# Retuning the per-period schedule: which A units run as whole fp32 matmuls, and how the embedding gathers of chunk 1 are batched

A Trainium2 kernel in raw Bass, reviewed for correctness before it was run.

## The reference

~~~python
import numpy as np
import jax
import jax.numpy as jnp
def _softmax(x, axis=-1):
    return jax.nn.softmax(x, axis=axis)
def _gelu(x):
    return jax.nn.gelu(x, approximate=True)
def _silu(x):
    return jax.nn.silu(x)
def _sigmoid(x):
    return jax.nn.sigmoid(x)
def _layernorm(x, axis=-1, eps=1e-05):
    m = jnp.mean(x, axis=axis, keepdims=True)
    v = jnp.var(x, axis=axis, keepdims=True)
    return (x - m) / jnp.sqrt(v + eps)
def _scatter_add(tgt, idx, src, axis=0):
    return tgt.at[idx].add(src)
def _segment_sum(src, seg, n):
    return jax.ops.segment_sum(src, seg, n)
kernel_name = 'mk_dlrm_tower_d1_rec_r8_466c62'
def setup_inputs(seed: int=0):
    np.random.seed(seed)
    _w = jnp.asarray
    def _rec_inputs():
        import jax
        import jax.numpy as jnp
        _tk = jax.random.key(seed)
        dense_ctx = jax.random.normal(jax.random.fold_in(_tk, 190), (512, 16), jnp.float32)
        ids = jnp.stack([jax.random.randint(jax.random.fold_in(_tk, 200 + f), (512,), 0, v, jnp.int32) for f, v in enumerate([125000, 125000, 125000, 1000, 12500, 12500, 1250, 12500, 1250, 1000, 1000, 1000, 12500, 1250, 1250, 1250, 1000, 12500, 12500, 12500, 1250, 1250, 1250, 1250, 1000, 1250, 1250, 1000, 1000, 1250, 1250, 1250])], axis=1)
        tbl_0 = 0.05 * jax.random.normal(jax.random.fold_in(_tk, 500 + 0), (125000, 64), jnp.float32)
        tbl_1 = 0.05 * jax.random.normal(jax.random.fold_in(_tk, 500 + 1), (125000, 64), jnp.float32)
        tbl_2 = 0.05 * jax.random.normal(jax.random.fold_in(_tk, 500 + 2), (125000, 64), jnp.float32)
        tbl_3 = 0.05 * jax.random.normal(jax.random.fold_in(_tk, 500 + 3), (1000, 64), jnp.float32)
        tbl_4 = 0.05 * jax.random.normal(jax.random.fold_in(_tk, 500 + 4), (12500, 64), jnp.float32)
        tbl_5 = 0.05 * jax.random.normal(jax.random.fold_in(_tk, 500 + 5), (12500, 64), jnp.float32)
        tbl_6 = 0.05 * jax.random.normal(jax.random.fold_in(_tk, 500 + 6), (1250, 64), jnp.float32)
        tbl_7 = 0.05 * jax.random.normal(jax.random.fold_in(_tk, 500 + 7), (12500, 64), jnp.float32)
        tbl_8 = 0.05 * jax.random.normal(jax.random.fold_in(_tk, 500 + 8), (1250, 64), jnp.float32)
        tbl_9 = 0.05 * jax.random.normal(jax.random.fold_in(_tk, 500 + 9), (1000, 64), jnp.float32)
        tbl_10 = 0.05 * jax.random.normal(jax.random.fold_in(_tk, 500 + 10), (1000, 64), jnp.float32)
        tbl_11 = 0.05 * jax.random.normal(jax.random.fold_in(_tk, 500 + 11), (1000, 64), jnp.float32)
        tbl_12 = 0.05 * jax.random.normal(jax.random.fold_in(_tk, 500 + 12), (12500, 64), jnp.float32)
        tbl_13 = 0.05 * jax.random.normal(jax.random.fold_in(_tk, 500 + 13), (1250, 64), jnp.float32)
        tbl_14 = 0.05 * jax.random.normal(jax.random.fold_in(_tk, 500 + 14), (1250, 64), jnp.float32)
        tbl_15 = 0.05 * jax.random.normal(jax.random.fold_in(_tk, 500 + 15), (1250, 64), jnp.float32)
        tbl_16 = 0.05 * jax.random.normal(jax.random.fold_in(_tk, 500 + 16), (1000, 64), jnp.float32)
        tbl_17 = 0.05 * jax.random.normal(jax.random.fold_in(_tk, 500 + 17), (12500, 64), jnp.float32)
        tbl_18 = 0.05 * jax.random.normal(jax.random.fold_in(_tk, 500 + 18), (12500, 64), jnp.float32)
        tbl_19 = 0.05 * jax.random.normal(jax.random.fold_in(_tk, 500 + 19), (12500, 64), jnp.float32)
        tbl_20 = 0.05 * jax.random.normal(jax.random.fold_in(_tk, 500 + 20), (1250, 64), jnp.float32)
        tbl_21 = 0.05 * jax.random.normal(jax.random.fold_in(_tk, 500 + 21), (1250, 64), jnp.float32)
        tbl_22 = 0.05 * jax.random.normal(jax.random.fold_in(_tk, 500 + 22), (1250, 64), jnp.float32)
        tbl_23 = 0.05 * jax.random.normal(jax.random.fold_in(_tk, 500 + 23), (1250, 64), jnp.float32)
        tbl_24 = 0.05 * jax.random.normal(jax.random.fold_in(_tk, 500 + 24), (1000, 64), jnp.float32)
        tbl_25 = 0.05 * jax.random.normal(jax.random.fold_in(_tk, 500 + 25), (1250, 64), jnp.float32)
        tbl_26 = 0.05 * jax.random.normal(jax.random.fold_in(_tk, 500 + 26), (1250, 64), jnp.float32)
        tbl_27 = 0.05 * jax.random.normal(jax.random.fold_in(_tk, 500 + 27), (1000, 64), jnp.float32)
        tbl_28 = 0.05 * jax.random.normal(jax.random.fold_in(_tk, 500 + 28), (1000, 64), jnp.float32)
        tbl_29 = 0.05 * jax.random.normal(jax.random.fold_in(_tk, 500 + 29), (1250, 64), jnp.float32)
        tbl_30 = 0.05 * jax.random.normal(jax.random.fold_in(_tk, 500 + 30), (1250, 64), jnp.float32)
        tbl_31 = 0.05 * jax.random.normal(jax.random.fold_in(_tk, 500 + 31), (1250, 64), jnp.float32)
        _rk = jax.random.fold_in(_tk, 7)
        W_top1 = 0.0693375 * jax.random.normal(jax.random.fold_in(_tk, 801), (208, 512), jnp.float32)
        W_top2 = 0.0441942 * jax.random.normal(jax.random.fold_in(_tk, 802), (512, 256), jnp.float32)
        W_top3 = 0.0625 * jax.random.normal(jax.random.fold_in(_tk, 803), (256, 1), jnp.float32)
        b_top1 = jnp.zeros((512,), jnp.float32)
        b_top2 = jnp.zeros((256,), jnp.float32)
        return (dense_ctx, ids, tbl_0, tbl_1, tbl_2, tbl_3, tbl_4, tbl_5, tbl_6, tbl_7, tbl_8, tbl_9, tbl_10, tbl_11, tbl_12, tbl_13, tbl_14, tbl_15, tbl_16, tbl_17, tbl_18, tbl_19, tbl_20, tbl_21, tbl_22, tbl_23, tbl_24, tbl_25, tbl_26, tbl_27, tbl_28, tbl_29, tbl_30, tbl_31, W_top1, b_top1, W_top2, b_top2, W_top3)
    dense_ctx, ids, tbl_0, tbl_1, tbl_2, tbl_3, tbl_4, tbl_5, tbl_6, tbl_7, tbl_8, tbl_9, tbl_10, tbl_11, tbl_12, tbl_13, tbl_14, tbl_15, tbl_16, tbl_17, tbl_18, tbl_19, tbl_20, tbl_21, tbl_22, tbl_23, tbl_24, tbl_25, tbl_26, tbl_27, tbl_28, tbl_29, tbl_30, tbl_31, W_top1, b_top1, W_top2, b_top2, W_top3 = _rec_inputs()
    def _L0_rec_setup():
        import jax, jax.numpy as jnp
        import numpy as np
        FIELD = 32
        DIM = 64
        LAYER_SIZE = (128, 128)
        def _cin(x, weights, biases):
            B, F, D = x.shape
            hidden = x
            finals = []
            n_layers = len(weights)
            for i, (w, b) in enumerate(zip(weights, biases)):
                size = w.shape[0]
                z = jnp.einsum('bhd,bfd->bhfd', hidden, x).reshape(B, hidden.shape[1] * F, D)
                y = jnp.einsum('bcd,oc->bod', z, w) + b[None, :, None]
                y = jax.nn.relu(y)
                if i != n_layers - 1:
                    hidden, direct = (y[:, :size // 2, :], y[:, size // 2:, :])
                else:
                    direct = y
                finals.append(direct)
            return jnp.concatenate(finals, axis=1).sum(-1)
        key = jax.random.key(seed)
        ks = jax.random.split(key, 5)
        B = 512
        x = jax.random.normal(ks[0], (B, FIELD, DIM), dtype=jnp.float32)
        field_nums = [FIELD]
        params = {}
        for i, size in enumerate(LAYER_SIZE):
            in_ch = field_nums[-1] * field_nums[0]
            fan = 1.0 / np.sqrt(in_ch)
            params[f'w{i}'] = jax.random.uniform(ks[1 + 2 * i % 4], (size, in_ch), minval=-fan, maxval=fan, dtype=jnp.float32)
            params[f'b{i}'] = jax.random.uniform(ks[2 + 2 * i % 4], (size,), minval=-fan, maxval=fan, dtype=jnp.float32)
            field_nums.append(size // 2)
        return {'cin_inputs': x, 'w0': params['w0'], 'b0': params['b0'], 'w1': params['w1'], 'b1': params['b1']}
    _L0_rec_all = _L0_rec_setup()
    _L0_rec_in = {k: v for k, v in _L0_rec_all.items() if k in ('w0', 'b0', 'w1', 'b1')}
    del _L0_rec_all
    return {'dense_ctx': dense_ctx, 'ids': ids, 'tbl_0': tbl_0, 'tbl_1': tbl_1, 'tbl_2': tbl_2, 'tbl_3': tbl_3, 'tbl_4': tbl_4, 'tbl_5': tbl_5, 'tbl_6': tbl_6, 'tbl_7': tbl_7, 'tbl_8': tbl_8, 'tbl_9': tbl_9, 'tbl_10': tbl_10, 'tbl_11': tbl_11, 'tbl_12': tbl_12, 'tbl_13': tbl_13, 'tbl_14': tbl_14, 'tbl_15': tbl_15, 'tbl_16': tbl_16, 'tbl_17': tbl_17, 'tbl_18': tbl_18, 'tbl_19': tbl_19, 'tbl_20': tbl_20, 'tbl_21': tbl_21, 'tbl_22': tbl_22, 'tbl_23': tbl_23, 'tbl_24': tbl_24, 'tbl_25': tbl_25, 'tbl_26': tbl_26, 'tbl_27': tbl_27, 'tbl_28': tbl_28, 'tbl_29': tbl_29, 'tbl_30': tbl_30, 'tbl_31': tbl_31, 'W_top1': W_top1, 'b_top1': b_top1, 'W_top2': W_top2, 'b_top2': b_top2, 'W_top3': W_top3, 'L0_rec_w0': _L0_rec_in['w0'], 'L0_rec_b0': _L0_rec_in['b0'], 'L0_rec_w1': _L0_rec_in['w1'], 'L0_rec_b1': _L0_rec_in['b1']}
def reference(dense_ctx, ids, tbl_0, tbl_1, tbl_2, tbl_3, tbl_4, tbl_5, tbl_6, tbl_7, tbl_8, tbl_9, tbl_10, tbl_11, tbl_12, tbl_13, tbl_14, tbl_15, tbl_16, tbl_17, tbl_18, tbl_19, tbl_20, tbl_21, tbl_22, tbl_23, tbl_24, tbl_25, tbl_26, tbl_27, tbl_28, tbl_29, tbl_30, tbl_31, W_top1, b_top1, W_top2, b_top2, W_top3, L0_rec_w0, L0_rec_b0, L0_rec_w1, L0_rec_b1):
    import jax
    import jax.numpy as jnp
    def _L0_rec_ref(cin_inputs, w0, b0, w1, b1):
        import jax, jax.numpy as jnp
        import numpy as np
        FIELD = 32
        DIM = 64
        LAYER_SIZE = (128, 128)
        def _cin(x, weights, biases):
            B, F, D = x.shape
            hidden = x
            finals = []
            n_layers = len(weights)
            for i, (w, b) in enumerate(zip(weights, biases)):
                size = w.shape[0]
                z = jnp.einsum('bhd,bfd->bhfd', hidden, x).reshape(B, hidden.shape[1] * F, D)
                y = jnp.einsum('bcd,oc->bod', z, w) + b[None, :, None]
                y = jax.nn.relu(y)
                if i != n_layers - 1:
                    hidden, direct = (y[:, :size // 2, :], y[:, size // 2:, :])
                else:
                    direct = y
                finals.append(direct)
            return jnp.concatenate(finals, axis=1).sum(-1)
        return _cin(cin_inputs, [w0, w1], [b0, b1])
    e = jnp.stack([tbl_0[ids[:, 0]], tbl_1[ids[:, 1]], tbl_2[ids[:, 2]], tbl_3[ids[:, 3]], tbl_4[ids[:, 4]], tbl_5[ids[:, 5]], tbl_6[ids[:, 6]], tbl_7[ids[:, 7]], tbl_8[ids[:, 8]], tbl_9[ids[:, 9]], tbl_10[ids[:, 10]], tbl_11[ids[:, 11]], tbl_12[ids[:, 12]], tbl_13[ids[:, 13]], tbl_14[ids[:, 14]], tbl_15[ids[:, 15]], tbl_16[ids[:, 16]], tbl_17[ids[:, 17]], tbl_18[ids[:, 18]], tbl_19[ids[:, 19]], tbl_20[ids[:, 20]], tbl_21[ids[:, 21]], tbl_22[ids[:, 22]], tbl_23[ids[:, 23]], tbl_24[ids[:, 24]], tbl_25[ids[:, 25]], tbl_26[ids[:, 26]], tbl_27[ids[:, 27]], tbl_28[ids[:, 28]], tbl_29[ids[:, 29]], tbl_30[ids[:, 30]], tbl_31[ids[:, 31]]], axis=1)
    z = _L0_rec_ref(e, L0_rec_w0, L0_rec_b0, L0_rec_w1, L0_rec_b1)
    z = z.reshape(z.shape[0], -1)
    h = jnp.concatenate([z, dense_ctx], axis=1)
    h = jnp.maximum(h @ W_top1 + b_top1, 0.0)
    h = jnp.maximum(h @ W_top2 + b_top2, 0.0)
    y = h @ W_top3
    return y
_drawn_inputs = setup_inputs
def setup_inputs(seed=0):
    import zlib
    import numpy as np
    out = dict(_drawn_inputs(seed))
    spreads = {'b_top1': (0.0, 0.418), 'b_top2': (0.0, 0.1)}
    factors = {'tbl_0': 8.0,
     'tbl_1': 8.0,
     'tbl_2': 8.0,
     'tbl_3': 8.0,
     'tbl_4': 8.0,
     'tbl_5': 8.0,
     'tbl_6': 8.0,
     'tbl_7': 8.0,
     'tbl_8': 8.0,
     'tbl_9': 8.0,
     'tbl_10': 8.0,
     'tbl_11': 8.0,
     'tbl_12': 8.0,
     'tbl_13': 8.0,
     'tbl_14': 8.0,
     'tbl_15': 8.0,
     'tbl_16': 8.0,
     'tbl_17': 8.0,
     'tbl_18': 8.0,
     'tbl_19': 8.0,
     'tbl_20': 8.0,
     'tbl_21': 8.0,
     'tbl_22': 8.0,
     'tbl_23': 8.0,
     'tbl_24': 8.0,
     'tbl_25': 8.0,
     'tbl_26': 8.0,
     'tbl_27': 8.0,
     'tbl_28': 8.0,
     'tbl_29': 8.0,
     'tbl_30': 8.0,
     'tbl_31': 8.0,
     'L0_rec_w1': 6.603}
    for name, (base, spread) in spreads.items():
        noise = np.random.default_rng([zlib.crc32(name.encode()), seed]).standard_normal(out[name].shape)
        drawn = base * np.exp(spread * noise) if base else spread * noise
        out[name] = jnp.asarray(drawn.astype(out[name].dtype))
    for name, factor in factors.items():
        out[name] = (out[name] * factor).astype(out[name].dtype)
    return out
~~~

## The kernel before

This version deadlocked:

~~~text
DeadlockException: Deadlock detected!
simulate(): machine quiescent with 41 timeline(s) still parked — deadlock:
  core 0 I-1776: parked on SemWait { wait: SyncWait { sync_type: semaphore, id: 129, ant_name: Some("hi"), wait_mode: sem_ge_imm, wait_value: Some(41), wait_reg: None }, receive_overhead_ns: 35 }
  core 0 I-1778: parked on DeviceAcquire { device: Engine { engine: Pool, component: WAIT_STAGE }, role: OTHER, parts: DeviceParts { mask: 65535, mode: 0 } }
  core 0 I-2715: parked on SemWait { wait: SyncWait { sync_type: semaphore, id: 134, ant_name: Some("s_mult"), wait_mode: sem_ge_imm, wait_value: Some(16), wait_reg: None }, receive_overhead_ns: 4 }
  core 0 I-405: parked on SemWait { wait: SyncWait { sync_type: semaphore, id: 109, ant_name: Some("x_stored1"), wait_mode: sem_ge_imm, wait_value: Some(416), wait_reg: None }, receive_overhead_ns: 0 }
  core 0 I-4444: parked on SemWait { wait: SyncWait { sync_type: semaphore, id: 123, ant_name: Some("xd_in1"), wait_mode: sem_ge_imm, wait_value: Some(512), wait_reg: None }, receive_overhead_ns: 11 }
  core 0 I-6480: parked on DeviceAcquire { device: Engine { engine: PE, component: WAIT_STAGE }, role: OTHER, parts: DeviceParts { mask: 65535, mode: 0 } }
  core 0 I-6480: parked on SemWait { wait: SyncWait { sync_type: semaphore, id: 128, ant_name: Some("mult"), wait_mode: sem_ge_imm, wait_value: Some(73), wait_reg: None }, receive_overhead_ns: 29 }
[cut]
~~~

~~~python
from contextlib import ExitStack
import concourse.bass as bass
from concourse import mybir
import numpy as np
F32 = mybir.dt.float32
F32R = mybir.dt.float32r
I32 = mybir.dt.int32
ALU = mybir.AluOpType
ACT = mybir.ActivationFunctionType
AX_X = mybir.AxisListType.X
P = 128
B, F, D = 512, 32, 64
H = 64
NC = B // P
NS = 8
N = NS * D
G = B // NS
GC = P // NS
T = 4
LAST = G - 1
REPEATS = 2
LAYER_2 = "ACBD"
HALF = dict(A=0, C=0, B=1, D=1)
SWAP = dict(A=0, C=1, B=0, D=1)
ZF, ZS = 5, 3
def mode(unit):
    name, g = unit
    if name in "PD" or unit == ("A", 0):
        return "F"
    if g == LAST and name != "A":
        return "F" if name == "B" else "V"
    if name == "A" and g < 13 and g % 6 == 2:
        return "F"
    if name == "C" and g < 45:
        return "V" if g % 3 == 0 else "P"
    return "P"
FIRST_BATCHES = [(0, 0, 12), (0, 12, 12), (0, 24, 6), (0, 30, 2)]
PER_PERIOD = [[3, 2] * 6 + [2], [2] * 16, [2] * 16]
LATER_BATCHES = [(c, sum(PER_PERIOD[c - 1][:i]), n) for c in range(1, NC) for i, n in enumerate(PER_PERIOD[c - 1])]
BATCHES = FIRST_BATCHES + LATER_BATCHES
BATCH_SEMS = 4
STORES = [sum(min(m, REPEATS) for b, _, m in BATCHES if b == c) for c in range(NC)]
def gathered_count(n):
    return 16 * sum(BATCHES[i][2] for i in range(n % BATCH_SEMS, n + 1, BATCH_SEMS))
def batch_of(g):
    return len(FIRST_BATCHES) + g if g < len(LATER_BATCHES) else None
def period(g):
    if g < 0:
        return [("P", 0)]
    return [u for u in [("A", g), ("P", g + 1), ("C", g), ("B", g), ("D", g)] if u[1] < G]
UNITS = [u for g in range(-1, G) for u in period(g)]
WHOLE = [u for u in UNITS if mode(u) == "F"]
SPLIT = [u for u in UNITS if mode(u) != "F"]
LOW = {m: [u for u in SPLIT if mode(u) == m] for m in "PV"}
NTH = {u: i + 1 for i, u in enumerate(UNITS)}
NTH_WHOLE = {u: i + 1 for i, u in enumerate(WHOLE)}
NTH_SPLIT = {u: i + 1 for i, u in enumerate(SPLIT)}
NTH_LOW = {u: i + 1 for m in "PV" for i, u in enumerate(LOW[m])}
WHOLE_NAMES = "PABD"
SPLIT_NAMES = "ACB"
def slot(u):
    return (NTH[u] - 1) % ZF
def split_slot(u):
    return (NTH_SPLIT[u] - 1) % ZS
def closing(g):
    if mode(("B", g)) != "F":
        return ("B", g)
    return ("C", g) if mode(("C", g)) != "F" else ("D", g)
def view(t, offset, dims):
    whole = t[:]
    return bass.AP(tensor=whole.tensor, offset=offset, ap=[list(whole.ap[0])] + [list(d) for d in dims])
def dlrm_tower(nc, dense_ctx, ids, tables, W_top1, b_top1, W_top2, b_top2, W_top3, w0, b0, w1, b1,
               eye, out):
    with ExitStack() as ctx:
        def sb(name, shape, dt=F32):
            return ctx.enter_context(nc.sbuf_tensor(name, shape, dt))
        def ps(name, shape):
            return ctx.enter_context(nc.psum_tensor(name, shape, F32))
        def sem(name):
            return ctx.enter_context(nc.semaphore(name))
        emb = sb("emb", [P, 2, F, D])
        idx = sb("idx", [P, NC, F], I32)
        wh = sb("wh", [P, len(SPLIT_NAMES), T, P], F32R)
        wl = sb("wl", [P, len(SPLIT_NAMES), T, P], F32R)
        wf = sb("wf", [P, len(WHOLE_NAMES), T, P])
        wSf = sb("wSf", [P, P])
        wS = sb("wS", [P, P], F32R)
        ident = sb("ident", [P, P])
        bias0 = sb("bias0", [P, 1])
        bias1 = sb("bias1", [P, 1])
        xs = sb("xs", [P, 3 * T + 2, N])
        zf = sb("zf", [P, ZF, T, N])
        zh = sb("zh", [P, ZS, T, N], F32R)
        zl = sb("zl", [P, ZS, T, N], F32R)
        zS = sb("zS", [P, N], F32R)
        zd = sb("zd", [P, B])
        zsum2 = sb("zsum2", [P, B])
        wt1a = sb("wt1a", [P, B])
        wt1b = sb("wt1b", [P, B])
        wt2 = sb("wt2", [P, 4, 256])
        wt3 = sb("wt3", [P, 2])
        bt1 = sb("bt1", [P, 4])
        bt2 = sb("bt2", [P, 2])
        dense = sb("dense", [P, NC, 16])
        xd = [xs[:, 0:T], xs[:, T:2 * T]]
        xe = xs[:, 2 * T:3 * T]
        x0 = xs[:, 3 * T]
        xt = xs[:, 3 * T + 1]
        xs_flat = xs[:].rearrange("p t n -> p (t n)")
        w0_twice = xs_flat[:, 0:2048]
        w0_ext = xs_flat[:, 2048:4096]
        w1_nat = xs_flat[:, 4096:6144]
        zf_flat = zf[:].rearrange("p a t n -> p (a t n)")
        w1_ext = zf_flat[:, 0:4096]
        sym = zf_flat[:, 4096:4096 + 512]
        sym16 = zf_flat[:, 4608:4608 + 128]
        w1_rot = zf_flat[:, 5120:5120 + 2048]
        emb_flat = emb[:].rearrange("p c f d -> p (c f d)")
        act1 = emb_flat[:, 0:2048].rearrange("p (m n) -> p m n", m=4)
        act2 = emb_flat[:, 2048:3072].rearrange("p (m n) -> p m n", m=2)
        yrow = emb_flat[0:1, 3072:3584]
        py1 = ps("py1", [P, 2, N])
        py2 = ps("py2", [P, 2, N])
        hid = ps("hid", [P, 2, N])
        px0 = ps("px0", [P, N])
        pzS = ps("pzS", [P, N])
        banks = [py1[:, 0], py2[:, 0], py2[:, 1], hid[:, 0], hid[:, 1]]
        top1 = [hid[:, 0], hid[:, 1], px0[:], py1[:, 0]]
        top2 = [pzS[:], py1[:, 1]]
        x_dram = nc.dram_tensor("x_dram", [NC, REPEATS * F, P * D], F32, kind="Internal")
        ids_in, consts_in, cin_in, top_in = sem("ids_in"), sem("consts_in"), sem("cin_in"), sem("top_in")
        gathered = [sem("gathered%d" % i) for i in range(BATCH_SEMS)]
        x_stored = [sem("x_stored%d" % c) for c in range(NC)]
        cleared, w_doubled, w_turned = sem("cleared"), sem("w_doubled"), sem("w_turned")
        w_high, w_low, s_low, dense_turned = sem("w_high"), sem("w_low"), sem("s_low"), sem("dense_turned")
        x0_in, xt_in, xe_in = sem("x0_in"), sem("xt_in"), sem("xe_in")
        xd_in = [sem("xd_in0"), sem("xd_in1")]
        x0_ready = sem("x0_ready")
        x_first = [sem("x_first0"), sem("x_first1")]
        first_half = sem("first_half")
        mult, hi, used_whole, used_split = sem("mult"), sem("hi"), sem("used_whole"), sem("used_split")
        lo = dict(V=sem("lo_v"), P=sem("lo_p"))
        s_mult, s_hi, s_lo = sem("s_mult"), sem("s_hi"), sem("s_lo")
        y1_ready, straight, swapped = sem("y1_ready"), sem("straight"), sem("swapped")
        dir1_ready, dir2_ready = sem("dir1_ready"), sem("dir2_ready")
        sum1_done, sum2_done = sem("sum1_done"), sem("sum2_done")
        top_mm, top_act = sem("top_mm"), sem("top_act")
        y_ready, y_out = sem("y_ready"), sem("y_out")
        def need_low(eng, u):
            eng.wait_ge(lo[mode(u)], NTH_LOW[u])
        def need_used(eng, u):
            if mode(u) == "F":
                eng.wait_ge(used_whole, NTH_WHOLE[u])
            else:
                eng.wait_ge(used_split, NTH_SPLIT[u])
        def rows(k, r):
            return x_dram[k // GC, r:r + 1, N * (k % GC):N * (k % GC) + N]
        def run_of_rows(k, r):
            src = rows(k, r)
            return bass.AP(tensor=src.tensor, offset=src.offset, ap=[[P * D, F], [1, N]])
        def load_x0(eng, k):
            if k % GC == 0:
                eng.wait_ge(x_stored[k // GC], 16 * STORES[k // GC])
            if k >= 1:
                eng.wait_ge(x0_ready, k)
            for j in range(4):
                eng.dma_start(x0[F * j:F * j + F], run_of_rows(k, 0)).then_inc(x0_in, 16)
        def load_xt(eng, k):
            if k >= 1:
                eng.wait_ge(s_mult, k)
            for j in range(4):
                eng.dma_start(xt[F * j:F * j + F], run_of_rows(k, 16)).then_inc(xt_in, 16)
        block = ctx.enter_context(nc.Block())
        @block.sync
        def _(sp):
            sp.dma_start(idx[:], ids.rearrange("(c p) f -> p c f", p=P)).then_inc(ids_in, 16)
            sp.dma_start(ident[:], eye).then_inc(consts_in, 16)
            sp.dma_start(w0_twice[:, 0:1024], w0).then_inc(cin_in, 16)
            sp.dma_start(w0_twice[:, 1024:2048], w0).then_inc(cin_in, 16)
            sp.dma_start(w1_nat, w1).then_inc(cin_in, 16)
            sp.dma_start(bias0[:], b0.rearrange("(p a) -> p a", a=1)).then_inc(consts_in, 16)
            sp.dma_start(bias1[:], b1.rearrange("(p a) -> p a", a=1)).then_inc(consts_in, 16)
            sp.dma_start(wt1a[H:P, :], W_top1[0:H, :]).then_inc(top_in, 16)
            sp.dma_start(wt1b[:], W_top1[H:H + P, :]).then_inc(top_in, 16)
            sp.dma_start(wt2[:], W_top2.rearrange("(k p) n -> p k n", p=P)).then_inc(top_in, 16)
            sp.dma_start(wt3[:], W_top3.rearrange("(k p) n -> p (k n)", p=P), allow_slow_non_contiguous=True).then_inc(top_in, 16)
            sp.dma_start(bt1[:], b_top1.rearrange("(k p) -> p k", p=P), allow_slow_non_contiguous=True).then_inc(top_in, 16)
            sp.dma_start(bt2[:], b_top2.rearrange("(k p) -> p k", p=P), allow_slow_non_contiguous=True).then_inc(top_in, 16)
            sp.dma_start(dense[:], dense_ctx.rearrange("(c p) n -> p c n", p=P)).then_inc(top_in, 16)
            sp.wait_ge(cleared, 2)
            sp.dma_start(wt1a[0:16, :], W_top1[H + P:H + P + 16, :]).then_inc(top_in, 16)
            def store_batch(n):
                c, f, m = BATCHES[n]
                sp.wait_ge(gathered[n % BATCH_SEMS], gathered_count(n))
                if m < REPEATS:
                    for i in range(m):
                        dst = x_dram[c, f + i:f + i + 1, :]
                        sp.dma_start(bass.AP(tensor=dst.tensor, offset=dst.offset, ap=[[D, P], [F * P * D, REPEATS], [1, D]]),
                                     view(emb, (c % 2 * F + f + i) * D, [[0, REPEATS], [1, D]])).then_inc(x_stored[c], 16)
                else:
                    for i in range(REPEATS):
                        dst = x_dram[c, i * F + f:i * F + f + 1, :]
                        sp.dma_start(bass.AP(tensor=dst.tensor, offset=dst.offset, ap=[[D, P], [P * D, m], [1, D]]),
                                     emb[:, c % 2, f:f + m, :]).then_inc(x_stored[c], 16)
            def block_rows(k, j, t, n=T):
                src = rows(k, 4 * t + j)
                return bass.AP(tensor=src.tensor, offset=src.offset, ap=[[P * D, F], [4 * P * D, n], [1, N]])
            def load_xd(k):
                if k >= 2:
                    sp.wait_ge(mult, NTH["C", k - 2])
                if k == 0:
                    for t in range(0, T, 2):
                        for j in (0, 2, 1, 3):
                            sp.dma_start(xd[0][F * j:F * j + F, t:t + 2], block_rows(0, j, t, 2)).then_inc(x_first[t // 2], 16)
                    return
                for j in (0, 2, 1, 3):
                    sp.dma_start(xd[k % 2][F * j:F * j + F], block_rows(k, j, 0)).then_inc(xd_in[k % 2], 16)
            def load_xe(k):
                if k >= 1:
                    sp.wait_ge(mult, NTH["D", k - 1])
                for j in (0, 2, 1, 3):
                    sp.dma_start(xe[F * j:F * j + F], block_rows(k, j, T)).then_inc(xe_in, 16)
            for n in range(len(FIRST_BATCHES)):
                store_batch(n)
            sp.wait_ge(w_turned, 6)
            sp.wait_ge(x_stored[0], 16 * STORES[0])
            load_xd(0)
            load_xd(1)
            load_xe(0)
            load_x0(sp, 2)
            for g in range(G):
                if g + 2 < G:
                    load_xt(sp, g + 2)
                if g + 3 < G:
                    load_x0(sp, g + 3)
                if g + 2 < G:
                    load_xd(g + 2)
                if g >= 1 and batch_of(g - 1) is not None:
                    store_batch(batch_of(g - 1))
                if g + 1 < G:
                    load_xe(g + 1)
            sp.wait_ge(y_ready, 1)
            sp.dma_start(out.rearrange("b a -> a b"), yrow).then_inc(y_out, 16)
            sp.wait_ge(y_out, 16)
        @block.gpsimd
        def _(pool):
            pool.wait_ge(ids_in, 16)
            def gather(n, i):
                c, first, m = BATCHES[n]
                if i >= m:
                    return
                f = first + i
                if i == 0 and c >= 2:
                    pool.wait_ge(x_stored[c - 2], 16 * STORES[c - 2])
                if i == 0 and n >= BATCH_SEMS:
                    pool.wait_ge(gathered[n % BATCH_SEMS], gathered_count(n - BATCH_SEMS))
                pool.indirect_dma_start(
                    out=emb[:, c % 2, f, :], out_offset=None, in_=tables[f],
                    in_offset=bass.IndirectOffsetOnAxis(ap=idx[:, c, f:f + 1], axis=0),
                ).then_inc(gathered[n % BATCH_SEMS], 16)
            def low(u):
                if mode(u) != "P":
                    return
                s, q = slot(u), split_slot(u)
                pool.wait_ge(hi, NTH_SPLIT[u])
                pool.tensor_tensor(zl[:, q], zf[:, s], zh[:, q].bitcast(F32), ALU.subtract).then_inc(lo["P"], 1)
            for n, (_, _, m) in enumerate(FIRST_BATCHES):
                for i in range(m):
                    gather(n, i)
            for g in range(G):
                n = batch_of(g)
                low(("A", g))
                if n is not None:
                    gather(n, 0)
                low(("C", g))
                if n is not None:
                    gather(n, 1)
                low(("B", g))
                if n is not None:
                    gather(n, 2)
        @block.scalar
        def _(act):
            for b, name in enumerate("PACBD"):
                act.wait_ge(w_turned, b + 1)
                if name in WHOLE_NAMES:
                    act.activation(wf[:, WHOLE_NAMES.index(name)].rearrange("p t n -> p (t n)"), banks[b], ACT.Copy).then_inc(w_high, 1)
                if name in SPLIT_NAMES:
                    act.activation(wh[:, SPLIT_NAMES.index(name)].rearrange("p t n -> p (t n)"), banks[b], ACT.Copy).then_inc(w_high, 1)
            act.wait_ge(w_turned, 6)
            act.activation(wS[:], pzS[:, 0:P], ACT.Copy).then_inc(w_high, 1)
            act.activation(wSf[:], pzS[:, 0:P], ACT.Copy).then_inc(w_high, 1)
            act.wait_ge(consts_in, 48)
            def copy_x0(k):
                act.wait_ge(x0_in, 64 * (k + 1))
                if k == 0:
                    act.wait_ge(s_low, 3)
                else:
                    act.wait_ge(s_mult, k)
                act.activation(px0[:], x0, ACT.Copy).then_inc(x0_ready, 1)
            def high(u):
                if mode(u) == "F":
                    return
                s, q, i = slot(u), split_slot(u), NTH_SPLIT[u]
                act.wait_ge(mult, NTH[u])
                if i > ZS:
                    act.wait_ge(used_split, i - ZS)
                act.activation(zh[:, q], zf[:, s], ACT.Copy).then_inc(hi, 1)
            def high_s(k):
                act.wait_ge(s_mult, k + 1)
                if k >= 1:
                    act.wait_ge(y1_ready, k)
                act.activation(zS[:], pzS[:], ACT.Copy).then_inc(s_hi, 1)
            def finish_straight(k):
                act.wait_ge(y1_ready, k + 1)
                if k >= 1:
                    act.wait_ge(mult, NTH["B", k - 1])
                else:
                    act.wait_ge(w_low, 3)
                act.activation(hid[0:H, 0], py1[0:H, k % 2], ACT.Relu, bias=bias0[0:H]).then_inc(straight, 1)
                act.activation(hid[H:P, 0], py1[0:H, k % 2], ACT.Relu, bias=bias0[0:H]).then_inc(straight, 1)
            def finish_dir1(k):
                act.activation(py1[H:P, k % 2], py1[H:P, k % 2], ACT.Relu, bias=bias0[H:P]).then_inc(dir1_ready, 1)
            def finish_swapped(k):
                if k >= 1:
                    act.wait_ge(mult, NTH["D", k - 1])
                act.activation(hid[0:F, 1], py1[F:H, k % 2], ACT.Relu, bias=bias0[F:H]).then_inc(swapped, 1)
                act.activation(hid[F:H, 1], py1[0:F, k % 2], ACT.Relu, bias=bias0[0:F]).then_inc(swapped, 1)
                act.wait_ge(swapped, 3 * k + 2)
                act.activation(hid[H:P, 1], hid[0:H, 1], ACT.Copy).then_inc(swapped, 1)
            def finish_2(g):
                need_used(act, closing(g))
                act.activation(py2[:, g % 2], py2[:, g % 2], ACT.Relu, bias=bias1[:]).then_inc(dir2_ready, 1)
            act.wait_ge(w_turned, 6)
            load_x0(act, 0)
            load_xt(act, 0)
            copy_x0(0)
            load_x0(act, 1)
            high_s(0)
            load_xt(act, 1)
            copy_x0(1)
            finish_straight(0)
            finish_dir1(0)
            finish_swapped(0)
            for g in range(G):
                high(("A", g))
                if g + 1 < G:
                    high_s(g + 1)
                    if g + 2 < G:
                        copy_x0(g + 2)
                high(("C", g))
                if g >= 1:
                    finish_2(g - 1)
                high(("B", g))
                if g + 1 < G:
                    finish_straight(g + 1)
                    finish_dir1(g + 1)
                    finish_swapped(g + 1)
            finish_2(LAST)
            for m in range(4):
                act.wait_ge(top_mm, m + 1)
                act.activation(act1[:, m], top1[m], ACT.Relu, bias=bt1[:, m:m + 1]).then_inc(top_act, 1)
            for m in range(2):
                act.wait_ge(top_mm, 4 + m + 1)
                act.activation(act2[:, m], top2[m], ACT.Relu, bias=bt2[:, m:m + 1]).then_inc(top_act, 1)
            act.wait_ge(top_mm, 7)
            act.activation(yrow, py2[0:1, 0], ACT.Copy).then_inc(y_ready, 1)
        @block.vector
        def _(dve):
            dve.memset(wt1a[0:H], 0.0).then_inc(cleared, 1)
            dve.memset(zd[0:H], 0.0).then_inc(cleared, 1)
            dve.wait_ge(cin_in, 48)
            dve.tensor_copy(w0_ext.rearrange("p (h a f) -> p h a f", a=2, f=F),
                            w0_twice[:, 0:1024].rearrange("p (h a f) -> p h a f", a=1, f=F)
                            .to_broadcast([P, F, 2, F])).then_inc(w_doubled, 1)
            dve.tensor_copy(w1_ext.rearrange("p (h a f) -> p h a f", a=2, f=F),
                            w1_nat.rearrange("p (h a f) -> p h a f", a=1, f=F)
                            .to_broadcast([P, H, 2, F])).then_inc(w_doubled, 1)
            dve.wait_ge(w_doubled, 2)
            straight_w = view(xs, 2048, [[1, 16], [2 * F + 1, F]])
            crossed_w = view(xs, 0, [[F, 16], [F + 1, F]])
            dve.tensor_tensor(sym.rearrange("p (r i) -> p r i", i=F), straight_w, crossed_w, ALU.add).then_inc(w_doubled, 1)
            dve.wait_ge(w_doubled, 3)
            dve.tensor_copy(sym[:, 0:F], view(xs, 2048, [[2 * F + 1, F]])).then_inc(w_doubled, 1)
            dve.tensor_copy(sym16.rearrange("p (j i) -> p j i", i=F),
                            view(xs, 2048 + 16, [[0, 4], [2 * F + 1, F]])).then_inc(w_doubled, 1)
            for half in range(2):
                for swap in range(2):
                    for u in range(2):
                        group = w1_rot[:, 512 * (2 * half + swap):512 * (2 * half + swap) + 512]
                        dve.tensor_copy(group.rearrange("p (s u i) -> p s u i", u=2, i=F)[:, :, u],
                                        view(zf, F * (u ^ swap) * 2 * F + 16 * half + u, [[2, 8], [2 * F + 1, F]])
                                        ).then_inc(w_doubled, 1)
            done = 0
            for b, name in enumerate("PACBD"):
                done += (name in WHOLE_NAMES) + (name in SPLIT_NAMES)
                if name in SPLIT_NAMES:
                    q = SPLIT_NAMES.index(name)
                    dve.wait_ge(w_high, done)
                    dve.tensor_tensor(wl[:, q].rearrange("p t n -> p (t n)"), banks[b],
                                      wh[:, q].rearrange("p t n -> p (t n)").bitcast(F32), ALU.subtract).then_inc(w_low, 1)
            dve.wait_ge(w_high, done + 2)
            dve.tensor_tensor(wS[32:64], wSf[32:64], wS[32:64].bitcast(F32), ALU.subtract).then_inc(s_low, 1)
            dve.tensor_tensor(wS[96:128], wSf[96:128], wS[96:128].bitcast(F32), ALU.subtract).then_inc(s_low, 1)
            dve.wait_ge(dense_turned, 1)
            dve.wait_ge(cleared, 2)
            dve.tensor_copy(zd[0:16], px0[0:16]).then_inc(s_low, 1)
            dve.wait_ge(w_turned, 6)
            def products(u):
                name, g = u
                if NTH[u] > ZF:
                    prev = UNITS[NTH[u] - 1 - ZF]
                    if mode(prev) == "F":
                        need_used(dve, prev)
                    else:
                        need_low(dve, prev)
                if u == ("P", 0):
                    dve.wait_ge(x0_ready, 1)
                    for t in range(0, T, 2):
                        dve.wait_ge(x_first[t // 2], 16 * 4)
                        half = dve.tensor_tensor(zf[:, slot(u), t:t + 2], xd[0][:, t:t + 2], view(px0, 0, [[0, 2], [1, N]]), ALU.mult)
                        half.then_inc(mult if t else first_half, 1)
                    return
                if name == "P":
                    dve.wait_ge(xd_in[g % 2], 16 * T * (g // 2 + g % 2))
                    dve.wait_ge(x0_ready, g + 1)
                    left, right = xd[g % 2], view(px0, 0, [[0, T], [1, N]])
                else:
                    if name == "A":
                        dve.wait_ge(straight, 2 * (g + 1))
                    if name == "C":
                        dve.wait_ge(swapped, 3 * (g + 1))
                    if name == "B":
                        dve.wait_ge(xe_in, 16 * T * (g + 1))
                    left, right = (xe if HALF[name] else xd[g % 2]), view(hid, N * SWAP[name], [[0, T], [1, N]])
                dve.tensor_tensor(zf[:, slot(u)], left, right, ALU.mult).then_inc(mult, 1)
            def products_s(k):
                dve.wait_ge(xt_in, 64 * (k + 1))
                if k >= 1:
                    dve.wait_ge(s_lo, k)
                dve.tensor_tensor(pzS[:], xt, px0[:], ALU.mult).then_inc(s_mult, 1)
            def low_s(k):
                dve.wait_ge(s_hi, k + 1)
                dve.tensor_tensor(zS[H:P], pzS[H:P], zS[H:P].bitcast(F32), ALU.subtract).then_inc(s_lo, 1)
            def low(u):
                if mode(u) != "V":
                    return
                s, q = slot(u), split_slot(u)
                dve.wait_ge(hi, NTH_SPLIT[u])
                dve.tensor_tensor(zl[:, q], zf[:, s], zh[:, q].bitcast(F32), ALU.subtract).then_inc(lo["V"], 1)
            def sum_1(k):
                dve.wait_ge(dir1_ready, k + 1)
                dve.tensor_reduce(zd[H:P, NS * k:NS * k + NS], py1[H:P, k % 2].rearrange("p (b d) -> p b d", d=D),
                                  AX_X, ALU.add).then_inc(sum1_done, 1)
            def sum_2(g):
                dve.wait_ge(dir2_ready, g + 1)
                dve.tensor_reduce(zsum2[:, NS * g:NS * g + NS], py2[:, g % 2].rearrange("p (b d) -> p b d", d=D),
                                  AX_X, ALU.add).then_inc(sum2_done, 1)
            products(("P", 0))
            products_s(0)
            low_s(0)
            for g in range(G):
                products(("A", g))
                sum_1(g)
                if g + 1 < G:
                    products(("P", g + 1))
                    products_s(g + 1)
                products(("C", g))
                if g + 1 < G:
                    low_s(g + 1)
                products(("B", g))
                if g >= 1:
                    sum_2(g - 1)
                low(("C", g))
                products(("D", g))
            sum_2(LAST)
        @block.tensor
        def _(pe):
            pe.wait_ge(consts_in, 48)
            pe.wait_ge(w_doubled, 5 + 8)
            for t in range(T * 5):
                src = sym[:, P * t:P * t + P] if t < T else w1_rot[:, P * (t - T):P * (t - T) + P]
                tr = pe.transpose(banks[t // T][:, P * (t % T):P * (t % T) + P], src, ident[:])
                if t % T == T - 1:
                    tr.then_inc(w_turned, 1)
            pe.transpose(pzS[:, 0:P], sym16, ident[:]).then_inc(w_turned, 1)
            pe.wait_ge(top_in, 16 * 8)
            for c in range(NC):
                tr = pe.transpose(px0[0:16, P * c:P * c + P], dense[:, c, :], ident[:])
            tr.then_inc(dense_turned, 1)
            def bank(u):
                return (py1 if u[0] == "P" else py2)[:, u[1] % 2]
            def main(u):
                name, g = u
                s, y, first = slot(u), bank(u), name in "PA"
                if name == "P" and g >= 2:
                    pe.wait_ge(swapped, 3 * (g - 1))
                    pe.wait_ge(sum1_done, g - 1)
                if name == "A" and g >= 2:
                    pe.wait_ge(sum2_done, g - 1)
                if mode(u) == "F":
                    ends = name != "P" and closing(g) == u
                    w = WHOLE_NAMES.index(name)
                    if u == ("P", 0):
                        pe.wait_ge(first_half, 1)
                    else:
                        pe.wait_ge(mult, NTH[u])
                    for h in range(T):
                        if u == ("P", 0) and h == 2:
                            pe.wait_ge(mult, 1)
                        mm = pe.matmul(y, wf[:, w, h], zf[:, s, h], start=first and h == 0, stop=ends and h == T - 1)
                    mm.then_inc(used_whole, 1)
                else:
                    q, w = split_slot(u), SPLIT_NAMES.index(name)
                    pe.wait_ge(hi, NTH_SPLIT[u])
                    for h in range(T):
                        pe.matmul(y, wh[:, w, h], zh[:, q, h], start=first and h == 0, stop=False)
                        pe.matmul(y, wl[:, w, h], zh[:, q, h], start=False, stop=False)
            def late(u):
                name, g = u
                if mode(u) == "F":
                    return
                q, w, y, ends = split_slot(u), SPLIT_NAMES.index(name), bank(u), closing(g) == u
                need_low(pe, u)
                for h in range(T):
                    mm = pe.matmul(y, wh[:, w, h], zl[:, q, h], start=False, stop=ends and h == T - 1)
                mm.then_inc(used_split, 1)
            def tail(k):
                pe.wait_ge(s_lo, k + 1)
                pe.matmul(py1[:, k % 2], wS[:], zS[:], start=False, stop=True).then_inc(y1_ready, 1)
            def top_1_begin(m):
                cols = slice(P * m, P * m + P)
                pe.matmul(top1[m], wt1a[:, cols], zd[:], start=True, stop=False)
            def top_1_end(m):
                pe.matmul(top1[m], wt1b[:, P * m:P * m + P], zsum2[:], start=False, stop=True).then_inc(top_mm, 1)
            pe.wait_ge(s_low, 3)
            pe.wait_ge(w_low, 3)
            def warm_up(n):
                for i in range(n):
                    pe.matmul(py2[:, 1], wf[:, 0, i % T], wf[:, 1].rearrange("p t n -> p (t n)"), start=True, stop=True)
            pe.wait_ge(x0_ready, 1)
            warm_up(4)
            main(("P", 0))
            tail(0)
            warm_up(3)
            for g in range(G):
                main(("A", g))
                if g >= 1:
                    late(("B", g - 1))
                if g + 1 < G:
                    main(("P", g + 1))
                    tail(g + 1)
                late(("A", g))
                main(("C", g))
                main(("B", g))
                main(("D", g))
                late(("C", g))
            late(("B", LAST))
            pe.wait_ge(mult, len(UNITS))
            pe.wait_ge(sum1_done, G)
            for m in range(4):
                top_1_begin(m)
            pe.wait_ge(sum2_done, G)
            for m in range(4):
                top_1_end(m)
            for m in range(2):
                for k in range(4):
                    if m == 0:
                        pe.wait_ge(top_act, k + 1)
                    mm = pe.matmul(top2[m], wt2[:, k, P * m:P * m + P], act1[:, k], start=k == 0, stop=k == 3)
                mm.then_inc(top_mm, 1)
            for k in range(2):
                pe.wait_ge(top_act, 4 + k + 1)
                mm = pe.matmul(py2[0:1, 0], wt3[:, k:k + 1], act2[:, k], start=k == 0, stop=k == 1)
            mm.then_inc(top_mm, 1)
_SMALL = ["W_top1", "b_top1", "W_top2", "b_top2", "W_top3", "L0_rec_w0", "L0_rec_b0", "L0_rec_w1", "L0_rec_b1"]
_INS = ["dense_ctx", "ids"] + ["tbl_%d" % f for f in range(F)] + _SMALL
def kernel(**inputs):
    import concourse.bacc as _bacc
    from concourse.bass_utils import run_bass_kernel_spmd as _run
    nc = _bacc.Bacc("TRN2", target_bir_lowering=False, num_devices=1)
    arrays, args = {}, {}
    given = {name: np.ascontiguousarray(inputs[name]) for name in _INS}
    given["eye"] = np.eye(P, dtype=np.float32)
    for name, a in given.items():
        arrays["in_" + name] = a
        args[name] = nc.dram_tensor("in_" + name, a.shape, mybir.dt.from_np(a.dtype), kind="ExternalInput").ap()
    out = nc.dram_tensor("out_0", (B, 1), F32, kind="ExternalOutput").ap()
    dlrm_tower(nc, args["dense_ctx"], args["ids"], [args["tbl_%d" % f] for f in range(F)],
               *[args[name] for name in _SMALL], args["eye"], out)
    r = _run(nc, [arrays], core_ids=[0])
    return r.results[0]["out_0"]
~~~

## The change

The kernel computes a two-layer CIN and a top MLP over 512 samples in 64 periods of eight samples. Gathers for the next 128-sample chunk are spread over the periods while the current chunk is computed. The change packs chunk 1's 32 gathers into twelve periods as batches of 3, 3 and 2, so that its stores end a period earlier and every later chunk moves forward with it. It also makes A a whole fp32 unit in periods 1, 4, 7 and 10, which relieves ScalarE and GpSimd of splitting work while the gathers are densest.

~~~diff
--- before.py
+++ after.py
@@ -28,15 +28,15 @@
     if name in "PD" or unit == ("A", 0):
         return "F"
     if g == LAST and name != "A":
         return "F" if name == "B" else "V"
-    if name == "A" and g < 13 and g % 6 == 2:
+    if name == "A" and g < 12 and g % 3 == 1:
         return "F"
-    if name == "C" and g < 45:
+    if name == "C" and g < 44:
         return "V" if g % 3 == 0 else "P"
     return "P"
 FIRST_BATCHES = [(0, 0, 12), (0, 12, 12), (0, 24, 6), (0, 30, 2)]
-PER_PERIOD = [[3, 2] * 6 + [2], [2] * 16, [2] * 16]
+PER_PERIOD = [[3, 3, 2] * 4, [2] * 16, [2] * 16]
 LATER_BATCHES = [(c, sum(PER_PERIOD[c - 1][:i]), n) for c in range(1, NC) for i, n in enumerate(PER_PERIOD[c - 1])]
 BATCHES = FIRST_BATCHES + LATER_BATCHES
 BATCH_SEMS = 4
 STORES = [sum(min(m, REPEATS) for b, _, m in BATCHES if b == c) for c in range(NC)]
~~~

## The check

The check is the build for the chip, then a run in the instruction-level simulator with its race detector on. The run must end, and the outputs must be finite and agree with the reference within bounds. The ways it can end:

A. it passes
B. a data race: two accesses to the same memory (SBUF, PSUM or DRAM) that nothing orders, a PSUM bank conflict among them
C. a semaphore race: a wait that different increments can meet, or an increment or clear that is not ordered with a wait and can change what the wait sees
D. deadlock or hang: instructions wait on each other for ever, whether the build finds the cycle, the simulator stops, or the run times out
E. NaN or inf turns up in an output or on the way
F. wrong values: finite, but they differ from the reference by more than the check allows
G. a read of memory that was never written or still holds another tile's data, or an access out of bounds
H. the build refuses the kernel: no space, an operand or instruction that the hardware rules do not allow, or a check of the builder such as low-precision accumulation
I. the chip stops the program with an error

## The review, before the run

**The earlier stall.** SP was parked on `x_stored1 >= 416`, which is 16·26, or thirteen batches of two stores. That wait is in `load_x0(sp, 16)`, issued at g = 13. The store of `batch_of(12)` also sits at g = 13, but later in the same queue, so SP waited for its own future store. The other parked waits follow from it:
- DVE waits `xd_in1 >= 512` for P 15.
- PE waits `mult >= 73`, which is P 15.
- ACT waits `s_mult >= 16`.
- Pool waits `hi >= 41`, which is C 14 under the old modes.

**Chunk boundaries now.** `[3, 3, 2] * 4` gives 12 batches and 32 fields.
- Chunk 1 is `batch_of(0..11)`, last stored at g = 12; `load_x0(16)` waits at g = 13 for 16·24.
- Chunk 2 is `batch_of(12..27)`, last stored at g = 28; `load_x0(32)` is at g = 29.
- Chunk 3 is `batch_of(28..43)`, last stored at g = 44; `load_x0(48)` is at g = 45.

Each boundary has one period of slack. `STORES` is recomputed from `BATCHES`. `load_xt`, `load_xd` and `load_xe` of a chunk come after that wait in SP order.

**emb reuse.** Chunk 2 gathers start at g = 12 behind `x_stored[0]`. Chunk 3 gathers start at g = 28 behind `x_stored[1]`, complete after SP's g = 12 stores. Pool issues at most three gathers per period, and `gather(n, 2)` covers the third. The later use of emb as `act1`/`act2` follows SP's waits on `x_stored[2]` and `x_stored[3]`, through the x0 loads to ACT.

**gathered semaphores.** Batch n+4 is issued only after Pool has waited for `gathered_count(n)`, so SP's wait for batch n cannot be met by later increments.

**Modes.** A is now whole at g = 0, 1, 4, 7 and 10. The `g < 44` edit for C changes no unit: 44 is "P" by `g % 3` or by fall-through, and 45 was already "P".

**zf slots.** `products` waits on the unit five earlier, with `need_used` if whole and `need_low` otherwise. For A 2 the previous owner is A 1, now whole, so DVE waits `used_whole`. PE increments in the order A g, P g+1, D g, matching `NTH_WHOLE`. `low` waits on `hi`, so ACT's read of zf is covered too.

**zh/zl slots.** The split order is C0=1, B0=2, C1=3, B1=4, A2=5, C2=6, B2=7, A3=8, C3=9, B3=10, C4=11, B4=12, A5=13.
- The waits on `used_split` are B1→C0, A2→B0, C2→C1, B2→B1, A3→A2, C3→C2, B3→B2, C4→A3, B4→C3 and A5→B3.
- Each of those `late` calls comes in PE order before any main that needs the new unit. `late(("B", 1))` follows only `main(("A", 2))`, which does not need B 2.
- `late` runs A g, C g, B g, as `NTH_SPLIT` counts. There is no cycle.

**PSUM.** A whole A still opens py2 with `start=first and h == 0`, and B still closes the group. Reuse of py2 is guarded by `sum2_done`. At g = 1 the last earlier PE use of that bank is `warm_up`, in PE order. ACT and DVE may share a py1 bank, but on different quadrants, which the Trainium skill's PSUM page allows.

**Last period.** C 63 is "V", and B 63 and D 63 are whole. `closing(63)` is C, whose `late` comes after both mains. The shifted slots use the generic previous unit: C 63 reuses P 63's slot and waits for `used_whole`.

**Numerics and space.** Whole fp32 replaces a three-product split, so accuracy does not fall. `wf` already holds A. No allocation changes.

The place that deserves the least trust is SP's queue around g = 13, 29 and 45, where loads and stores share one order. The counts above close it. What remains is that the stalled run never exercised the later periods.

Chances: A 0.87, B 0.03, C 0.02, D 0.04, E 0.005, F 0.02, G 0.005, H 0.005, I 0.005.

Forecast: A

## The result

The version passed the check. It also gave the right result on a Trainium2 chip.

## Why

**The stall of the earlier try.** In the SP loop body, `load_x0(sp, g + 3)` stands before `store_batch(batch_of(g - 1))`.

- **Before the change:** chunk 1 had 13 batches with two stores each, so `STORES[1]` was 26. At g = 13 SP reached `eng.wait_ge(x_stored[k // GC], 16 * STORES[k // GC])` for chunk 1 with the value 16·26 = 416, which is the parked wait in the log. The last of those stores, `batch_of(12)`, came later in the same trip of the same queue. SP was both waiter and holder.
- **After the change:** `[[3, 3, 2] * 4, [2] * 16, [2] * 16]` covers chunk 1's same 32 fields in 12 batches. The last one, `batch_of(11)`, is stored in trip 12, and the wait at g = 13 asks for 16·24 = 384.

The old list had the same order at the later boundaries. Chunk 2 ended with `batch_of(28)`, stored at g = 29 behind `load_x0(32)`. Chunk 3 ended with `batch_of(44)`, stored at g = 45 behind `load_x0(48)`. Only the first stall was seen, since the run stopped there. One batch fewer in chunk 1 moves both later ends to g = 28 and g = 44, just ahead of their waits. A thirteenth batch would bring the stall back, as the earlier run shows.

**The stores can start.** The store at g = 12 waits for gathers that Pool issues in its own trip 11. Those need C 11 at the latest, and the loads for that period were issued by SP trips before 12. Pool calls `gather(n, 0)`, `gather(n, 1)` and `gather(n, 2)`, which is enough for three. A batch of four would leave its fourth gather unissued and SP short of `gathered_count` (not run).

**Gather counts.** Four semaphores serve the batches in turn, and Pool runs `pool.wait_ge(gathered[n % BATCH_SEMS], gathered_count(n - BATCH_SEMS))` before it issues on one again. The full sum of a batch can therefore not be made up by a later batch. The new sizes enter through `BATCHES` on both sides.

**emb reuse.** Chunk 3 overwrites chunk 1's half of `emb` from Pool trip 28, behind `pool.wait_ge(x_stored[c - 2], 16 * STORES[c - 2])`. That value is the full total for the chunk, so every store has finished reading.

**A as a whole unit in periods 1, 4, 7 and 10.**
- A split unit's `zf` slot is free once `low` is done. A whole unit's slot is read by PE itself.
- `products` asks for the mode of the previous owner and takes `need_used(dve, prev)` or `need_low(dve, prev)`.
- PE increments `used_whole` for A g, then P g+1, then D g, the order in which `NTH_WHOLE` counts them.
- `used_split` follows B g−1, A g, C g, with the whole A left out on both sides.
- Waiting only for `mult` before rewriting the slot would let DVE overwrite data that PE still reads (not run).

**Numbers.** A whole A still opens its `py2` bank with `start=first and h == 0`, and the closing unit is still B. `wf` held A's weights already, because A 0 was whole.

**Not settled.** The new batch list was not run with the old modes, nor the new modes with the old list. By the code, the batch list alone removes SP's wait for itself, and the `g < 44` edit changes no unit's mode. Nothing shown gives the speed of either version.

## On a chip

A simulator pass leaves open what the chip itself does; here a Trainium2 run gave the right result. In the code, the waits on `x_stored` and `gathered` ask for full totals, which fits the rule of the Trainium skill's page "DMA: Bandwidth & Descriptors" that only the full count says that all data landed.

## The review in hindsight

The forecast was right. The deciding step was to place SP's own wait and store in loop order: "The store of `batch_of(12)` also sits at g = 13, but later in the same queue, so SP waited for its own future store". Counting the new list then put the last stores at g = 12, 28 and 44, ahead of the waits at g = 13, 29 and 45. The review also matched the other parked waits to units that hang behind this one.

One statement is loose: "Each boundary has one period of slack." Inside a trip the store follows `load_x0`, so trip 12 is the last that can hold chunk 1's final store, and the same goes for 28 and 44. There is no spare period: one more batch before any of the three ends stalls again. The review also did not say that the old list would have stalled at the second and third boundaries too, so that three places had to be cured and not one.

## What to carry to other kernels

When one queue both issues stores and waits for their total, write down the trip and the place within the trip of the last store and of the wait, for every chunk boundary and not only the one in the log. A change in the number of batches of one chunk shifts the batches of all later chunks, so recount each boundary. When a unit changes mode, check that the wait for its buffer changes to the new last reader and that the counted order still equals the issue order.
